# A change to a kernel

A Trainium2 kernel in raw Bass. Each change is traced through the code before it is run; then its result is given, and at the end why.

## The inputs

The reference program's inputs, by name, type and shape:

~~~text
L0_attn_hidden_states: float32 [2, 1024, 256]
L0_attn_Wx: float32 [128, 256]
L0_attn_bx: float32 [128]
L0_attn_Wz: float32 [512, 256]
L0_attn_bz: float32 [512]
L0_attn_conv_w: float32 [512, 1, 4]
L0_attn_conv_b: float32 [512]
L0_attn_WB: float32 [128, 256]
L0_attn_WC: float32 [512, 256]
L0_attn_Wdt_down: float32 [128, 256]
L0_attn_Wdt: float32 [512, 128]
L0_attn_bdt: float32 [512]
L0_attn_A_log: float32 [512, 16]
L0_attn_D: float32 [512]
L0_attn_Wout: float32 [256, 512]
L0_attn_bout: float32 [256]
L0_ffn_gate_kernel: float32 [256, 8]
L0_ffn_w0_kernel: float32 [8, 256, 512]
L0_ffn_w1_kernel: float32 [8, 256, 512]
L0_ffn_wo_kernel: float32 [8, 512, 256]
L0_c: float32 [2, 256]
L0_wmod: float32 [256, 1536]
~~~

## The kernel

This version passes the check below. Parts that the changes do not touch are left out, as marked.

~~~python
import itertools
from contextlib import ExitStack
import numpy as np
import concourse.bass as bass
from concourse import mybir
F32 = mybir.dt.float32
BF16 = mybir.dt.bfloat16
U32 = mybir.dt.uint32
I32 = mybir.dt.int32
ALU = mybir.AluOpType
ACT = mybir.ActivationFunctionType
AX = mybir.AxisListType
P = 128
NB = 2
L = 1024
DM = 256
DIN = 512
DXB = 128
DS = 16
DC = 4
NE = 8
MLP = 512
T = NB * L
NT = T // P
NTB = L // P
KD = DM // P
CH = DIN // P
HF = 512
BLK = P // DS
NG = NB * CH
GS = NG * DS
HC = P // DS
HB = P // (DIN // DXB) // DS
PARTS = 3
KM = MLP // P
LAG = 4
RC = 4
HR = 4
PR = 2
SHARED = (2, 6, 10, 14)
OWN = DS - len(SHARED)
NS = (2 * T - NE) // P + NE
EPS = 1e-5
XW = DM + 5
BX, CB, BDT, DD, BZ, CW, AL = 0, CH, 2 * CH, 3 * CH, 4 * CH, 5 * CH, 5 * CH + CH * DC
NCOL = AL + DIN // BLK
CI8, CIS, CYW, CTRI = P, P + NE, P + NE + NS, P + NE + NS + 2 * P - BLK
SPAIRS = (NS - 3) // 2
RT = T + P
XR = NE * RT + 8 * P
NQ = 4
TQ = NT // NQ
NX = NS - NE
assert NS % 2 and NS - T * 2 // P <= 8
def adaln_mamba_moe(nc, x, cols, rows, consts, sels, cT, wmod, wx, wz, wB, wC, wdd, wdt, wout, gate, w0, w1, wo, out):
    ctx = ExitStack()
    with ctx:
        def sb(name, shape, dt=F32):
            return ctx.enter_context(nc.sbuf_tensor(name, shape, dt))
        def sem(name):
            return ctx.enter_context(nc.semaphore(name))
        xs_dram = nc.dram_tensor("expert_in_scratch", (XR, XW), F32, kind="Internal").ap()
        rows_dram = nc.dram_tensor("mod_rows_scratch", (NB, 4 * DM), F32, kind="Internal").ap()
        B_dram = nc.dram_tensor("B_parts_scratch", (NG, PARTS, 32, L), BF16, kind="Internal").ap()
        A_dram = nc.dram_tensor("A_scratch", (DIN, DS), F32, kind="Internal").ap()
        C_dram = nc.dram_tensor("C_scratch", (NB * DIN, L), F32, kind="Internal").ap()
        du_dram = nc.dram_tensor("du_scratch", (NG, P, L), F32, kind="Internal").ap()
        PS = ctx.enter_context(nc.psum_tensor("PS", [P, 8, HF], F32))
        x_tok = sb("x_tok", [P, NT, DM])
        hT = sb("hT", [P, KD, T])
        uT = sb("uT", [P, NB * CH, L])
# ... lines 72 to 91 left out
        wout0 = sb("wout0", [P, CH, DM])
        w12 = sb("w12", [P, 4, NT])
        posu = sb("posu", [P, 2, NT], U32)
        etab = sb("etab", [P, NS], I32)
        rtab = sb("rtab", [P, NS], I32)
# ... lines 97 to 100 left out
        ptab = sb("ptab", [P, NS], U32)
        nhalf = sb("nhalf", [P, NT])
        spread = sb("spread", [P, L])
        stat = sb("stat", [P, NT, 6])
        mv = sb("mv", [P, NT, 2])
        rstd = sb("rstd", [P, NT])
        Y = sb("Y", [P, NB * CH * L])
        POOL = 2 * NE * KD * MLP + NT * XW
        pool = sb("pool", [P, POOL])
        def carve(area, size):
            at = [0]
            def take(n, dt=F32):
                words = n if dt is not BF16 else n // 2
                a = area[:, at[0]:at[0] + words]
                at[0] += words
                assert at[0] <= size, at[0]
                return a if dt is F32 else a.bitcast(dt)
            return take
        take = carve(Y, NB * CH * L)
# ... lines 120 to 162 left out
        w1_sb = take(NE * KD * MLP).rearrange("p (e k n) -> p e k n", e=NE, k=KD)
        h2row = take(NT * XW).rearrange("p (t n) -> p t n", t=NT)
        take = carve(hT[:, :, :].rearrange("p k n -> p (k n)"), KD * T)
        x2n = take(TQ * DM).rearrange("p (r n) -> p r n", r=TQ)
        h2s = take(2 * KD * P).rearrange("p (r k n) -> p r k n", r=2, k=KD)
        top8 = take(NT * 8).rearrange("p (t n) -> p t n", t=NT)
        i8 = take(NT * 8, U32).rearrange("p (t n) -> p t n", t=NT)
        idx2 = take(NT * 2).rearrange("p (q i t) -> p q i t", q=NQ, i=2)
        lgt = take(NT * NE).rearrange("p (t n) -> p t n", t=NT)
        oh = take(2 * NT * NE).rearrange("p (q i t n) -> p q i t n", q=NQ, i=2, t=TQ)
        ohp = take(2 * NT * NE).rearrange("p (q i t n) -> p q i t n", q=NQ, i=2, t=TQ)
        ohs = take(NT * NE, BF16).rearrange("p (t n) -> p t n", t=NT)
        sums = take(NQ * NE, BF16).rearrange("p (q n) -> p q n", q=NQ)
        gsum = take(NQ * NE).rearrange("p (q n) -> p q n", q=NQ)
        tri = take(P, BF16)
        ones = take(P, BF16)
        onef = take(NE)
        e_rows = take(NE)
        place = take(NT * NE).rearrange("p (t n) -> p t n", t=NT)
        posf = take(2 * NT).rearrange("p (q i t) -> p q i t", q=NQ, i=2)
        cnt = take(NE)
        cnti = take(NE, I32)
# ... lines 185 to 228 left out
        route_step, gap_done, ex_done, max_done, index_done, picked, rank_mm, rank_read, count_mm = (
            sem(n) for n in ("route_step", "gap_done", "ex_done", "max_done", "index_done", "picked", "rank_mm", "rank_read", "count_mm"))
        w01_in, wo_in, sent, xg_in = sem("w01_in"), sem("wo_in"), [sem(f"sent{q}") for q in range(NQ)], [sem("xg_in0"), sem("xg_in1")]
        xT_mm, xT_done, h0_mm, h01_mm, sil_done, inter_done = (sem(n) for n in ("xT_mm", "xT_done", "h0_mm", "h01_mm", "sil_done", "inter_done"))
        iT_mm, iT_done, oe_mm, yo_done = (sem(n) for n in ("iT_mm", "iT_done", "oe_mm", "yo_done"))
        x2_out, noted, meta_done, gsel_done, yo_free, added = (sem(n) for n in ("x2_out", "noted", "meta_done", "gsel_done", "yo_free", "added"))
        col_in = sem("col_in")
        ident_by_in, wdt_in, wz_in, placed_w = (sem(n) for n in ("ident_by_in", "wdt_in", "wz_in", "placed_w"))
        placed, tails_known, ready_known, arrived = sem("placed"), sem("tails_known"), sem("ready_known"), sem("arrived")
        def o_bank(t):
            return (4, 5)[t] if t < 2 else (t - 2) % 4
        def by_place(rows):
            return rows.rearrange("(h b) n -> b h n", h=HC)
        def owned_to(k):
            return k - shared_to(k)
        def shared_to(k):
            return sum(j < k for j in SHARED)
        def pair(bank):
            return PS[:, bank:bank + 2, :].rearrange("p a n -> p (a n)")
# ... lines 248 to 251 left out
        def _(sp):
            wmod_rows = wmod.rearrange("(k p) n -> p k n", p=P)
            def x_rows(q):
                sp.dma_start(x_tok[:, 4 * q:4 * q + 4, :], x_dram[:, 4 * q:4 * q + 4, :]).then_inc(x_in[q], 16)
# ... lines 256 to 286 left out
            def C_to_dram(b, c):
                sp.wait_ge(C_copied, b * CH + c + 2)
                sp.dma_start(C_dram[b * DIN + c * P:b * DIN + c * P + P, :], C_st[:, c % 2, :]).then_inc(C_out[c % 2], 16)
            def taps_of(c):
                for k in range(DC):
                    sp.dma_start(taps[P // DC * k:P // DC * (k + 1), c % 2, :],
                                 x_pad[P // CH * c:P // CH * (c + 1), k:k + L]).then_inc(taps_in[c % 2], 16)
            def du_to_dram(g):
                sp.wait_ge(du_made, g + 1)
                sp.dma_start(du_dram[g], du_st[g % 2]).then_inc(du_out[g % 2], 16)
# ... lines 297 to 321 left out
            def B_of(g2, r):
                sp.dma_start(stk[0:PARTS * 32, r, :],
                             B_dram[bass.ds(g2 * 2 + r, 1)].rearrange("g a i n -> (g a i) n")).then_inc(stk_in[r], 16)
            def du_of(g2, r):
                sp.dma_start(du[:, r, :], du_dram[bass.ds(g2 * 2 + r, 1)].rearrange("g p n -> (g p) n")).then_inc(du_in[r], 16)
            def w0_of(e):
                sp.wait_ge(exp_done, DS * (e + 1))
                sp.dma_start(w0_sb[:, e], w0[e].rearrange("(k p) n -> p k n", p=P)).then_inc(w01_in, 16)
# ... lines 330 to 359 left out
            for e in range(NE):
                sp.dma_start(wo_sb[:, e], wo[e].rearrange("(k p) n -> p k n", p=P)).then_inc(wo_in, 16)
            for q in range(NQ):
                tiles = slice(TQ * q, TQ * q + TQ)
                sp.wait_ge(x2_step, TQ * q + TQ)
                sp.dma_start(out_dram[:, tiles, :], x_tok[:, tiles, :]).then_inc(x2_out, 16)
            def rows_in(first, r):
                sp.dma_start(xg[:, r, :], xs_dram[bass.ds(first, P), :]).then_inc(xg_in[r], 16)
            sp.wait_ge(o_mm, NT)
            sp.wait_ge(ready_known, 1)
            sp.sem_inc(arrived, 1)
            for q in range(NQ - 1):
                sp.wait_ge(sent[q], 16 * 2 * TQ)
            for e in range(NE):
# ... lines 374 to 382 left out
            def row_of(slot):
                return sp.value_load(rtab[0:1, bass.ds(slot, 1)], min_val=0, max_val=XR - P)
            with sp.Fori(NE // 2 - 1, SPAIRS) as s2:
                for r in range(2):
                    first = row_of(s2 * 2 + (r + 2))
                    sp.wait_ge(xT_mm, s2 * 2 + (r + 1))
                    sp.sem_inc(passed, 1)
                    sp.wait_ge(meta_done, s2 * 8 + 4 * (r + 1))
                    rows_in(first, r)
            sp.wait_ge(xT_mm, NS - 2)
            sp.wait_ge(meta_done, 4 * (NS - 2))
            rows_in(row_of(NS - 1), 0)
        @block.tensor
        def _(pe):
# ... lines 397 to 433 left out
            with pe.Fori(0, NB) as b:
                def project(bank, k_chunks, w, rhs, done):
                    for half in range(2):
                        for k in range(k_chunks):
                            m = pe.matmul(PS[:, bank + half, :], w(k), rhs(k, half), start=k == 0, stop=k == k_chunks - 1)
                    m.then_inc(done, 1)
                def h_cols(k, half):
                    return hT[:, k, bass.ds(b * L + half * HF, HF)]
                def x_of():
                    pe.wait_ge(h_done, NB * 4)
                    pe.wait_ge(u_done, b * CH + 2)
                    project(2, KD, lambda k: wx_sb[:, k, :], h_cols, x_mm)
                def conv(c):
                    pe.wait_ge(taps_in[c % 2], b * (64 * CH // 2) + (16 + 64 * (c // 2 + 1)))
                    pe.wait_ge(u_done, b * CH + (c + 1))
                    if c == 1:
                        pe.wait_ge(xpad_done, b + 1)
                    project(2 * (c % 2), 1, lambda k: w_conv[:, c, :],
                            lambda k, half: taps[:, c % 2, HF * half:HF * half + HF], conv_mm)
                def dd_of():
                    pe.wait_ge(dt_free, b * CH + 1)
                    project(4, KD, lambda k: wdd_sb[:, k, :], h_cols, six_mm)
                def B_of():
                    pe.wait_ge(C_copied, b * CH + 1)
                    project(6, KD, lambda k: wB_sb[:, k, :], h_cols, six_mm)
                def dt_of(c):
                    pe.wait_ge(dt_free, b * CH + (c + 1))
                    if c == 0:
                        pe.wait_ge(placed_w, 1)
                    project(4, 1, lambda k: wdt_sb[:, P * c:P * c + P],
                            lambda k, half: dtd[:, HF * half:HF * half + HF], dt_mm)
                def C_of(c):
                    if c == 0:
                        pe.wait_ge(wC_in, 16)
                        pe.wait_ge(six_copied, b * 2 + 2)
                    else:
                        pe.wait_ge(C_copied, b * CH + (c + 1))
                    project(6, KD, lambda k: wC_sb[:, k, P * c:P * c + P], h_cols, C_mm)
# ... lines 472 to 501 left out
            def front(g2, r, k):
# ... lines 503 to 505 left out
                if k - 1 in SHARED:
                    pe.wait_ge(spread_in, g2 * (2 * len(SHARED)) + (r * len(SHARED) + shared_to(k)))
                else:
                    pe.wait_ge(dbu_done, g2 * (2 * OWN) + (r * OWN + owned_to(k) + 1))
                for half in range(2):
                    m = pe.matmul(PS[:, 4 + half, :], sel[0:PARTS * 32, k, :], stk[0:PARTS * 32, r, HF * half:HF * half + HF],
                                  start=True, stop=True)
                m.then_inc(brep_mm, 1)
                if k == DS - 1:
                    pe.wait_ge(brep_mm, n)
                    pe.sem_inc(stk_free, 1)
            def back(g2, r, k):
                if k == 0:
                    pe.wait_ge(yev_done, g2 * 2 + (r + 1))
                    pe.wait_ge(ud_done, g2 * 2 + (r + 1))
                    for half in range(2):
                        pe.matmul(PS[:, 6 + half, :], ident[:, :],
                                  uT[:, bass.ds(g2 * 2 + r, 1), HF * half:HF * half + HF].rearrange("p c n -> p (c n)"),
                                  start=True, stop=False)
                pe.wait_ge(prod_done, g2 * (2 * DS) + (r * DS + k + 1 + RC))
                for half in range(2):
                    m = pe.matmul(PS[:, 6 + half, :], ident[:, :], prod[:, k % PR, HF * half:HF * half + HF],
                                  start=False, stop=k == DS - 1)
                m.then_inc(ysum_done, 1)
            def outward_y(t):
                b, at = t // NTB, t % NTB * P
                if t == 0:
                    pe.wait_ge(folded, 2)
                    pe.wait_ge(gated, CH)
                    pe.wait_ge(dbu_done, 1 + NG * OWN)
                    pe.wait_ge(spread_in, NG * len(SHARED))
                if t in (2, 4):
                    pe.wait_ge(scan_done, 2 + NG * DS - (t == 2))
                if t == NTB:
                    pe.wait_ge(gated, CH * NB)
                if t >= 6:
                    pe.wait_ge(x2_step, t - 3)
                for k in range(CH):
                    m = pe.matmul(PS[:, o_bank(t), 0:DM], uT[:, b * CH + k, at:at + P], (wout0, wout_sb)[b][:, k, :],
                                  start=k == 0, stop=k == CH - 1)
                m.then_inc(o_mm, 1)
            def blocks_of(g2, last):
                for r in range(2):
                    for k in range(DS):
                        if k + LAG < DS:
                            front(g2, r, k + LAG)
                        elif r == 0 or not last:
                            front(g2 + r, 1 - r, k + LAG - DS)
                        ending = last and r == 1 and k >= DS - 3
                        if ending and k == DS - 3:
                            outward_y(0)
                            outward_y(1)
                        back(g2, r, k)
                        if ending:
                            outward_y(k - DS + 5)
            for k in range(LAG):
                front(0, 0, k)
            with pe.Fori(0, NG // 2 - 1) as g2:
                blocks_of(g2, False)
            blocks_of(NG // 2 - 1, True)
            def turn_h2(t):
                pe.wait_ge(h2_rows, t + 1)
                if t >= 2:
                    pe.wait_ge(h2_done, t - 1)
                for k in range(KD):
                    m = pe.transpose(PS[:, 4 + t % 2, P * k:P * k + P], h2row[:, t, P * k:P * k + P], ident[:, :])
                m.then_inc(h2_mm, 1)
            def logits(t):
                q, i = t // TQ, t % TQ
                pe.wait_ge(h2_done, t + 1)
                if q >= 2 and i == 0:
                    pe.wait_ge(rank_read, q - 1)
                for k in range(KD):
                    m = pe.matmul(PS[:, 6 + q % 2, NE * i:NE * i + NE], h2s[:, t % 2, k, :], gate_sb[:, k, :],
                                  start=k == 0, stop=k == KD - 1)
                m.then_inc(g_mm, 1)
            def ranks(q):
                pe.wait_ge(picked, q + 1)
                for i in range(TQ + (q >= NQ - 2)):
                    to = PS[:, 6 + q % 2, P + NE * i:P + NE * i + NE]
                    parts = [(ones, ohs[:, TQ * q + j, :]) for j in range(i)]
                    if q:
                        parts.append((ones, sums[:, q, :]))
                    if i < TQ:
                        parts.append((tri, ohs[:, TQ * q + i, :]))
                    for n, (w, rhs) in enumerate(parts):
                        m = pe.matmul(to, w, rhs, start=n == 0, stop=n == len(parts) - 1)
                m.then_inc(rank_mm, 1)
            for t in range(5, 2 * TQ):
                outward_y(t)
            for q in range(NQ):
                first = TQ * q
                turn_h2(first)
                for t in range(first + 1, first + TQ):
                    turn_h2(t)
                    logits(t - 1)
                logits(first + TQ - 1)
                if q < NQ - 2:
                    outward_y(first + 2 * TQ)
                ranks(q)
                if q < NQ - 2:
                    for t in range(first + 2 * TQ + 1, first + 3 * TQ):
                        outward_y(t)
            def turn(s2, r):
                pe.wait_ge(xg_in[r], s2 * 16 + 16)
                pe.wait_ge(xT_done, s2 * 2 + (r + 1))
                for k in range(KD):
                    m = pe.transpose(PS[:, 0, P * k:P * k + P], xg[:, r, P * k:P * k + P], ident[:, :])
                m.then_inc(xT_mm, 1)
            def expert_of(s2, r):
                return pe.value_load(etab[0:1, bass.ds(s2 * 2 + r, 1)], min_val=0, max_val=NE - 1)
            def hidden(s2, r, e=None):
                if e is None:
                    e = expert_of(s2, r)
                pe.wait_ge(xT_done, s2 * 2 + (r + 2))
                pe.wait_ge(inter_done, s2 * 2 + (r + 1))
                for bank, w, ready in ((2 + 2 * r, w0_sb, h0_mm), (3 + 2 * r, w1_sb, h01_mm)):
                    for k in range(KD):
                        m = pe.matmul(PS[:, bank, :], xgT[:, r, k, :],
                                      w[:, bass.ds(e, 1), k, :].rearrange("p e n -> p (e n)"), start=k == 0, stop=k == KD - 1)
                    m.then_inc(ready, 1)
            def turn_inter(s2, r):
                pe.wait_ge(inter_done, s2 * 2 + (r + 3))
                pe.wait_ge(iT_done, s2 * 2 + (r + 1))
                for k in range(KM):
                    m = pe.transpose(PS[:, 1, P * k:P * k + P], inter[:, r, P * k:P * k + P], ident[:, :])
                m.then_inc(iT_mm, 1)
            def outward(s2, r):
                e = expert_of(s2, r)
                pe.wait_ge(iT_done, s2 * 2 + (r + 2))
                pe.wait_ge(yo_done, s2 * 2 + (r + 1))
                for k in range(KM):
                    m = pe.matmul(PS[:, 6 + r, 0:DM], intT[:, r, k, :],
                                  wo_sb[:, bass.ds(e, 1), k, :].rearrange("p e n -> p (e n)"), start=k == 0, stop=k == KM - 1)
                m.then_inc(oe_mm, 1)
            pe.wait_ge(x2_step, NT)
            pe.wait_ge(w01_in, 16 * 2 * NE)
            pe.wait_ge(wo_in, 16 * NE)
            pe.sem_inc(xT_done, 1)
            pe.sem_inc(inter_done, 2)
            pe.sem_inc(iT_done, 1)
            pe.sem_inc(yo_done, 2)
            turn(0, 0)
            turn(0, 1)
            hidden(0, 0, 0)
            pe.wait_ge(c_over, 1)
            with pe.Fori(0, SPAIRS) as s2:
                for r in range(2):
                    turn(s2 + 1, r)
                    turn_inter(s2, r)
                    hidden(s2 + r, 1 - r)
                    outward(s2, r)
            turn(SPAIRS + 1, 0)
            turn_inter(SPAIRS, 0)
            hidden(SPAIRS, 1)
            outward(SPAIRS, 0)
            turn_inter(SPAIRS, 1)
            hidden(SPAIRS + 1, 0)
            outward(SPAIRS, 1)
            turn_inter(SPAIRS + 1, 0)
            outward(SPAIRS + 1, 0)
        @block.scalar
        def _(act):
            act.dma_start(cT_sb, cT.rearrange("(k p) n -> p k n", p=P)).then_inc(cT_in, 16)
            act.dma_start(ident[:, :], consts[:, 0:P]).then_inc(ident_in, 16)
            act.dma_start(ident_by, by_place(consts[:, 0:P])).then_inc(ident_by_in, 16)
            act.dma_start(col[:, 0:AL], by_place(cols[:, 0:AL])).then_inc(col_in, 16)
            act.dma_start(col[:, AL:NCOL], cols[:, AL:NCOL]).then_inc(col_in, 16)
            act.wait_ge(cT_in, 16)
            act.activation(sc, cT_sb, ACT.Silu).then_inc(silu_c, 1)
            for k in range(KD):
                act.dma_start(wx_sb[:, k, :], wx[P * k:P * k + P, :].rearrange("p (h i s) -> p h i s", i=DIN // DXB, s=DS)[:, :, 0, :]
                              ).then_inc(wa_in, 16)
            act.dma_start(tri_f[:, :], consts[:, CTRI:CTRI + P]).then_inc(small_in, 16)
            act.dma_start(iota8[:, :], consts[:, CI8:CI8 + NE]).then_inc(small_in, 16)
            act.dma_start(iota_s[:, :], consts[:, CIS:CIS + NS]).then_inc(small_in, 16)
            for c in range(CH):
                act.dma_start(bx_rows[HB * DS * c:HB * DS * c + HB * DS, :],
                              cols[:, BX + c:BX + c + 1].rearrange("(h i s) n -> h i s n", h=HB, s=DS)[:, 0],
                              allow_slow_non_contiguous=True).then_inc(bx_in, 16)
            act.wait_ge(w_conv_mm, 1)
            act.activation(w_conv, PS[:, 2, :].rearrange("p (c m) -> p c m", c=CH), ACT.Copy).then_inc(w_conv_done, 1)
            act.wait_ge(mod_step, 2)
            def decay_rates():
                act.wait_ge(acol_in, 16 * CH)
                for n in range(NB):
                    act.activation(negA[:, n, :], acol[:, :, :].rearrange("p c s -> p (c s)"), ACT.Exp).then_inc(col_done, 1)
            def place_columns(dst, src):
                act.activation(dst.rearrange("p (t b h) -> p t b h", b=DS, h=HC),
                               src.rearrange("p (t h b) -> p t b h", b=DS, h=HC), ACT.Copy).then_inc(placed_w, 1)
# ... lines 696 to 710 left out
                def padded():
                    act.wait_ge(x_mm, b + 1)
                    for r in range(2):
                        act.wait_ge(taps_in[r], b * (64 * CH // 2) + 16)
                    act.activation(x_pad[:, DC - 1:DC - 1 + L], pair(2), ACT.Identity, bias=bx_rows[:, :]).then_inc(xpad_done, 1)
                def silu_u(c):
                    act.wait_ge(conv_mm, b * CH + (c + 3))
                    act.activation(uT[:, bass.ds(b * CH + c, 1), :], pair(2 * (c % 2)).unsqueeze(1), ACT.Silu,
                                   bias=col[:, CB + c:CB + c + 1]).then_inc(u_done, 1)
                def softplus_in(c):
                    act.wait_ge(dt_mm, b * CH + (c + 1))
                    act.wait_ge(sp_min, b * CH + (c + 1))
                    act.activation(spa[:, c % 2, :], pair(4), ACT.Abs, bias=bdt2[:, c:c + 1]).then_inc(sp_abs, 1)
                    act.activation(delta[:, bass.ds(b * CH + c, 1), :], pair(4).unsqueeze(1),
                                   ACT.Relu, bias=bdt2[:, c:c + 1]).then_inc(dt_free, 1)
                    act.wait_ge(sp_abs, b * CH + (c + 1))
                    act.activation(spa[:, c % 2, :], spa[:, c % 2, :], ACT.Exp, scale=-1.0).then_inc(sp_exp, 1)
                def ln_w(c):
                    act.wait_ge(sp_w, b * CH + (c + 1))
                    act.activation(spl[:, c % 2, :], spw[:, c % 2, :], ACT.Ln).then_inc(sp_ln, 1)
# ... lines 731 to 751 left out
            def spread_rows():
                act.wait_ge(sels_in, 16)
                for j in range(HB):
                    act.activation(sel[0:PARTS * 32].rearrange("p s (b j q) -> p j s b q", j=HB, b=DS)[:, j],
                                   state_rows[0:PARTS * 32, DS * j:DS * j + DS].unsqueeze(2).unsqueeze(3)
                                   .broadcast_to([PARTS * 32, DS, DS, HC // HB]), ACT.Copy).then_inc(sel_done, 1)
# ... lines 758 to 771 left out
            def decays(g2, r, k):
                n = r * DS + k
                act.wait_ge(scan_done, g2 * (2 * DS) + (n + 1))
                act.activation(pair(2 * (k % 2)).unsqueeze(1),
                               delta[:, bass.ds(g2 * 2 + r, 1), :], ACT.Exp,
                               scale=decay[:, bass.ds(g2 * (2 * DS) + n, 1)]).then_inc(exp_done, 1)
            def spread_B(g2, r, k):
                act.wait_ge(brep_mm, g2 * (2 * DS) + (r * DS + k + 1))
                act.activation(spread[:, :], pair(4), ACT.Copy).then_inc(spread_in, 1)
            def leave(g2, r):
                act.wait_ge(ysum_done, g2 * (2 * DS) + ((r + 1) * DS + RC))
                act.sem_inc(passed, 1)
                act.activation(uT[:, bass.ds(g2 * 2 + r, 1), :], pair(6).unsqueeze(1),
                               ACT.Copy).then_inc(yev_done, 1)
            def skip(g2, r):
                chunk = uT[:, bass.ds(g2 * 2 + r, 1), :]
                act.activation(chunk, chunk, ACT.Copy, scale=Dcol[:, bass.ds(g2 * 2 + r, 1)]).then_inc(ud_done, 1)
            def decays_of(g2, first):
                for r in range(2):
                    for k in range(DS):
                        decays(g2, r, k)
                        if k == 1:
                            skip(g2, r)
                        if k + 1 in SHARED:
                            spread_B(g2, r, k + 1)
                        if k == LAG - 1 and not (first and r == 0):
                            leave(g2 - (1 - r), 1 - r)
            decays_of(0, True)
# ... lines 800 to 802 left out
            def take_h2(t):
                act.wait_ge(h2_mm, t + 1)
                if t >= 2:
                    act.wait_ge(g_mm, t - 1)
                act.activation(h2s[:, t % 2], PS[:, 4 + t % 2, 0:DM].rearrange("p (k n) -> p k n", k=KD), ACT.Copy).then_inc(h2_done, 1)
            def gap_exp(q):
                tiles = slice(TQ * q, TQ * q + TQ)
                act.wait_ge(gap_done, q + 1)
                act.activation(w12[:, 1, tiles], w12[:, 0, tiles], ACT.Exp).then_inc(ex_done, 1)
            for q in range(NQ):
                for t in range(TQ * q, TQ * q + TQ):
                    take_h2(t)
                gap_exp(q)
            def take_rows(s2, r):
                act.wait_ge(xT_mm, s2 * 2 + (r + 1))
                act.wait_ge(h01_mm, s2 * 2 + (r + 1))
                act.activation(xgT[:, r], PS[:, 0, 0:DM].rearrange("p (k n) -> p k n", k=KD),
                               ACT.Copy).then_inc(xT_done, 1)
            def silu_h(s2, r):
                act.wait_ge(h0_mm, s2 * 2 + (r + 1))
                act.wait_ge(inter_done, s2 * 2 + (r + 1))
                act.activation(sil[:, r, :], PS[:, 2 + 2 * r, :], ACT.Silu).then_inc(sil_done, 1)
# ... lines 825 to 836 left out
        def _(dve):
            dve.wait_ge(ident_by_in, 16)
            dve.tensor_reduce(heads, ident_by.rearrange("p (h i s) -> p h s i", h=HB, s=DS), AX.X, ALU.add).then_inc(heads_done, 1)
            def measured_x(q):
                dve.wait_ge(x_in[q], 16)
                for t in range(4 * q, 4 * q + 4):
                    dve.bn_stats(stat[:, t, :], x_tok[:, t, :]).then_inc(stat_done, 1)
            def gathered_x(b):
                for t in range(NTB * b, NTB * b + NTB):
                    dve.wait_ge(stat_done, t + 1)
                    dve.bn_aggr(mv[:, t, :], stat[:, t, :]).then_inc(aggr_done, 1)
            def normal_x(b):
                dve.wait_ge(rstd_done, b * 2 + 2)
                for j in range(2):
                    if b:
                        dve.wait_ge(turned, (b - 1) * 2 + (j + 1))
                    for t in range(4):
                        at = b * NTB + (4 * j + t)
                        dve.tensor_scalar(xn[:, j, t, :], x_tok[:, at, :], mv[:, at, 0:1],
                                          rstd[:, at:at + 1], ALU.subtract, ALU.mult).then_inc(xn_done, 1)
# ... lines 857 to 905 left out
                def one_plus(c):
                    dve.wait_ge(sp_exp, b * CH + (c + 1))
                    dve.tensor_scalar(spw[:, c % 2, :], spa[:, c % 2, :], 1.0, None, ALU.add).then_inc(sp_w, 1)
                def rounding(c):
                    dve.wait_ge(sp_ln, b * CH + (c + 1))
                    dve.scalar_tensor_tensor(spw[:, c % 2, :], spw[:, c % 2, :], -1.0, spa[:, c % 2, :],
                                             ALU.add, ALU.subtract).then_inc(sp_k, 1)
                def delta_of(c):
                    dve.wait_ge(sp_k, b * CH + (c + 1))
                    dve.tensor_tensor(spl[:, c % 2, :], spl[:, c % 2, :], spw[:, c % 2, :], ALU.subtract).then_inc(sp_sub, 1)
                    dve.wait_ge(sp_sub, b * CH + (c + 1))
                    dve.tensor_tensor(spl[:, c % 2, :], spl[:, c % 2, :], spa[:, c % 2, :], ALU.min).then_inc(sp_min, 1)
                    dve.wait_ge(sp_min, b * CH + (c + 3))
                    dve.wait_ge(dt_free, b * CH + (c + 2))
                    chunk = delta[:, bass.ds(b * CH + c, 1), :]
                    dve.tensor_tensor(chunk, spl[:, c % 2:c % 2 + 1, :], chunk, ALU.add).then_inc(delta_done, 1)
                def copy_C(c):
                    dve.wait_ge(C_mm, b * CH + (c + 1))
                    dve.wait_ge(C_out[c % 2], b * 32 + 16 * (c // 2 + 1))
                    dve.tensor_copy(C_st[:, c % 2, :], pair(6)).then_inc(C_copied, 1)
# ... lines 926 to 960 left out
            def drive(g2, r, k):
                n = r * DS + k
                if k == 0:
                    dve.wait_ge(du_in[r], g2 * 16 + 16)
                dve.wait_ge(brep_mm, g2 * (2 * DS) + (n + 1))
                dve.wait_ge(scan_done, g2 * (2 * DS) + (n + 1))
                dve.tensor_tensor(dbu[:, owned_to(k) % 2, :], pair(4), du[:, r, :], ALU.mult).then_inc(dbu_done, 1)
            def scan(g2, r, k):
                n = r * DS + k
                dve.wait_ge(exp_done, g2 * (2 * DS) + (n + 1))
                if k in SHARED:
                    driven = spread[:, :]
                    dve.wait_ge(shared_done, g2 * (2 * len(SHARED)) + (r * len(SHARED) + shared_to(k) + 1))
                else:
                    driven = dbu[:, owned_to(k) % 2, :]
                    dve.wait_ge(dbu_done, g2 * (2 * OWN) + (r * OWN + owned_to(k) + 2))
# ... lines 977 to 979 left out
            def driven_of(g2, last):
                for r in range(2):
                    for k in range(1, DS):
                        if k not in SHARED:
                            drive(g2, r, k)
                        scan(g2, r, k - 1)
                    if r == 0 or not last:
                        drive(g2 + r, 1 - r, 0)
                    scan(g2, r, DS - 1)
# ... lines 989 to 993 left out
            def step(ins):
                ins.then_inc(route_step, 1)
                route[0] += 1
            def settled():
                dve.wait_ge(route_step, route[0])
            def route_tables():
                dve.wait_ge(prod_done, RC + NG * DS)
                step(dve.tensor_copy(tri, tri_f[:, :]))
                step(dve.memset(ones, 1.0))
                step(dve.memset(onef, 1.0))
                step(dve.tensor_scalar(e_rows, iota8[:, :], float(RT), None, ALU.mult))
                step(dve.tensor_copy(ef[:, 0:NE], iota8[:, :]))
                step(dve.tensor_copy(etab[:, 0:NE], iota8[:, :]))
                settled()
                step(dve.tensor_scalar(own_row, e_rows, since[:, :], float(T), ALU.subtract, ALU.add))
            def added_y(t):
                dve.wait_ge(o_mm, t + 1)
                dve.tensor_tensor(x_tok[:, t, :], PS[:, o_bank(t), 0:DM], x_tok[:, t, :], ALU.add).then_inc(x2_step, 1)
            def measured(t):
                dve.wait_ge(x2_step, t + 1)
                dve.bn_stats(stat[:, t, :], x_tok[:, t, :]).then_inc(stat2_done, 1)
            def gathered(t):
                dve.wait_ge(stat2_done, t + 1)
                dve.bn_aggr(mv[:, t, :], stat[:, t, :]).then_inc(aggr2_done, 1)
            def centre(t):
                if t >= TQ:
                    dve.wait_ge(h2_rows, t - TQ + 1)
                dve.wait_ge(aggr2_done, t + 1)
                dve.scalar_tensor_tensor(x2n[:, t % TQ, :], x_tok[:, t, :], mv[:, t, 0:1], grow[:, t // NTB, 2, :],
                                         ALU.subtract, ALU.mult).then_inc(centred, 1)
            def h2_of(t):
                dve.wait_ge(centred, t + 1)
                dve.wait_ge(rstd2_done, 2 * (t // TQ) + 2)
                dve.scalar_tensor_tensor(h2row[:, t, 0:DM], x2n[:, t % TQ, :], rstd[:, t:t + 1], grow[:, t // NTB, 3, :],
                                         ALU.mult, ALU.add).then_inc(h2_rows, 1)
            def pick(q):
                tiles = slice(TQ * q, TQ * q + TQ)
                dve.wait_ge(g_mm, TQ * q + TQ)
                step(dve.tensor_copy(lgt[:, tiles, :].rearrange("p t n -> p (t n)"), PS[:, 6 + q % 2, 0:TQ * NE]))
                settled()
                for t in range(TQ * q, TQ * q + TQ):
                    dve.max(top8[:, t, :], lgt[:, t, :]).then_inc(max_done, 1)
                for t in range(TQ * q, TQ * q + TQ):
                    dve.wait_ge(max_done, t + 1)
                    dve.max_index(i8[:, t, :], top8[:, t, :], lgt[:, t, :]).then_inc(index_done, 1)
                dve.tensor_tensor(w12[:, 0, tiles], top8[:, tiles, 1], top8[:, tiles, 0], ALU.subtract).then_inc(gap_done, 1)
                dve.wait_ge(index_done, TQ * q + TQ)
                step(dve.tensor_copy(idx2[:, q].rearrange("p i t -> p t i"), i8[:, tiles, 0:2]))
                settled()
                step(dve.tensor_tensor(oh[:, q], iota8[:, :].unsqueeze(1).unsqueeze(1).broadcast_to([P, 2, TQ, NE]),
                                       idx2[:, q].unsqueeze(3).broadcast_to([P, 2, TQ, NE]), ALU.is_equal))
                settled()
                step(dve.tensor_tensor(ohs[:, tiles, :], oh[:, q, 0], oh[:, q, 1], ALU.add))
                settled()
                dve.sem_inc(picked, 1)
                if q < NQ - 1:
                    step(dve.tensor_reduce(gsum[:, q, :], ohs[:, tiles, :].rearrange("p t n -> p n t"), AX.X, ALU.add))
                    settled()
                    if q:
                        step(dve.tensor_tensor(sums[:, q + 1, :], sums[:, q, :], gsum[:, q, :], ALU.add))
                    else:
                        step(dve.tensor_copy(sums[:, q + 1, :], gsum[:, q, :]))
            def weights(q):
                tiles = slice(TQ * q, TQ * q + TQ)
                dve.wait_ge(ex_done, q + 1)
                step(dve.tensor_scalar(w12[:, 2, tiles], w12[:, 1, tiles], 1.0, None, ALU.add))
                step(dve.tensor_copy(h2row[:, tiles, DM + 2], idx2[:, q, 0, :]))
                settled()
                step(dve.reciprocal(w12[:, 2, tiles], w12[:, 2, tiles]))
                settled()
                step(dve.tensor_tensor(h2row[:, tiles, DM + 4], w12[:, 1, tiles], w12[:, 2, tiles], ALU.mult))
                settled()
                step(dve.tensor_tensor(h2row[:, tiles, DM + 3], w12[:, 2, tiles], h2row[:, tiles, DM + 4], ALU.subtract))
            def place_of(q):
                tiles = slice(TQ * q, TQ * q + TQ)
                dve.wait_ge(rank_mm, q + 1)
                step(dve.tensor_tensor(place[:, tiles, :], PS[:, 6 + q % 2, P:P + TQ * NE].rearrange("p (t n) -> p t n", n=NE),
                                       e_rows.unsqueeze(1).broadcast_to([P, TQ, NE]), ALU.add))
                settled()
                dve.sem_inc(rank_read, 1)
                step(dve.tensor_tensor(ohp[:, q], oh[:, q], place[:, tiles, :].unsqueeze(1).broadcast_to([P, 2, TQ, NE]), ALU.mult))
                settled()
                step(dve.tensor_reduce(posf[:, q], ohp[:, q], AX.X, ALU.add))
                settled()
                step(dve.tensor_copy(posu[:, :, tiles], posf[:, q]))
                settled()
                dve.sem_inc(placed, 1)
                if q == NQ - 2:
                    step(dve.tensor_scalar(late, PS[:, 6 + q % 2, P + TQ * NE:P + TQ * NE + NE], float(P), 1.0,
                                           ALU.is_lt, ALU.add))
                    settled()
                    dve.tensor_copy(ready[:, :], late).then_inc(ready_known, 1)
            def gate_y(c):
                dve.wait_ge(yev_done, 1 + c + 1)
                dve.tensor_tensor(uT[:, c, :], uT[:, c, :], szT[:, c, :], ALU.mult).then_inc(gated, 1)
            def residual(q):
                first = TQ * q
                added_y(first)
                for t in range(first + 1, first + TQ):
                    added_y(t)
                    measured(t - 1)
                measured(first + TQ - 1)
                for t in range(first, first + TQ):
                    gathered(t)
            def normal_h2(q):
                for t in range(TQ * q, TQ * q + TQ):
                    centre(t)
                if q == 0:
                    dve.wait_ge(ysum_done, RC + NG * DS)
                for t in range(TQ * q, TQ * q + TQ):
                    h2_of(t)
            residual(0)
            route_tables()
            normal_h2(0)
            gate_y(NG - 1)
            for q in range(NQ):
                if q < NQ - 1:
                    residual(q + 1)
                pick(q)
                weights(q)
                place_of(q)
                if q < NQ - 1:
                    normal_h2(q + 1)
            step(dve.tensor_copy(cnt, PS[:, 6 + (NQ - 1) % 2, P + TQ * NE:P + TQ * NE + NE]))
            settled()
            dve.tensor_tensor(tail_row[:, :], cnt, own_row, ALU.add).then_inc(tails_known, 1)
            step(dve.tensor_scalar(cnti, cnt, -1.0, 0.0, ALU.add, ALU.max))
            dve.wait_ge(tails_known, 1)
            settled()
            step(dve.tensor_scalar(cnti, cnti, 7, None, ALU.arith_shift_right))
            settled()
            step(dve.tensor_copy(cnt, cnti))
            settled()
            step(dve.tensor_tensor_scan(off, onef, cnt, 0.0, ALU.mult, ALU.add))
            step(dve.tensor_scalar(fall, cnt, float(-P), float(RT), ALU.mult, ALU.add))
            settled()
            step(dve.tensor_tensor(reach, iota_s[:, 0:NX].unsqueeze(1).broadcast_to([P, NE, NX]),
                                   off.unsqueeze(2).broadcast_to([P, NE, NX]), ALU.is_ge))
            settled()
            step(dve.tensor_reduce(ef[:, NE:NS], reach.rearrange("p j s -> p s j"), AX.X, ALU.add))
            settled()
            step(dve.tensor_scalar(etab[:, NE:NS], ef[:, NE:NS], float(NE - 1), None, ALU.min))
            step(dve.tensor_tensor(reach, reach, fall.unsqueeze(2).broadcast_to([P, NE, NX]), ALU.mult))
            settled()
            step(dve.tensor_reduce(rf, reach.rearrange("p j s -> p s j"), AX.X, ALU.add))
            settled()
            step(dve.scalar_tensor_tensor(rf, iota_s[:, 1:NX + 1], float(P), rf, ALU.mult, ALU.add))
            settled()
            step(dve.tensor_copy(rtab[:, NE:NS], rf))
            dve.drain().then_inc(c_over, 1)
            def gate_h(s2, r):
                dve.wait_ge(sil_done, s2 * 2 + (r + 1))
                dve.wait_ge(h01_mm, s2 * 2 + (r + 3))
                dve.wait_ge(iT_mm, s2 * 2 + (r + 1))
                dve.tensor_tensor(inter[:, r, :], sil[:, r, :], PS[:, 3 + 2 * r, :], ALU.mult).then_inc(inter_done, 1)
            def take_inter(s2, r):
                dve.wait_ge(iT_mm, s2 * 2 + (r + 3))
                dve.wait_ge(oe_mm, s2 * 2 + (r + 1))
                dve.tensor_copy(intT[:, r].rearrange("p k n -> p (k n)"), PS[:, 1, :]).then_inc(iT_done, 1)
            def noted_of(s2, r):
                slot = bass.ds(s2 * 2 + r, 1)
                dve.wait_ge(xg_in[r], s2 * 16 + 16)
                dve.tensor_scalar(wsel[:, slot], xg[:, r, DM + 2:DM + 3], ef[:, slot], xg[:, r, DM + 3:DM + 4],
                                  ALU.is_equal, ALU.mult).then_inc(meta_done, 1)
                dve.tensor_copy(btab[:, slot], xg[:, r, DM + 1:DM + 2]).then_inc(meta_done, 1)
                dve.tensor_scalar(ptab[:, slot], xg[:, r, DM:DM + 1], -1.0, float(T), ALU.mult, ALU.add).then_inc(meta_done, 1)
                dve.wait_ge(meta_done, s2 * 8 + (4 * r + 1))
                dve.tensor_tensor(wtab[:, slot], wsel[:, slot], xg[:, r, DM + 4:DM + 5], ALU.add).then_inc(meta_done, 1)
            def leave(s2, r):
                slot = bass.ds(s2 * 2 + r, 1)
                dve.wait_ge(meta_done, s2 * 8 + 4 * (r + 1))
                dve.wait_ge(yo_done, s2 * 2 + (r + 1))
                dve.scalar_tensor_tensor(gsel[:, r, :], grow[:, 1, 1, :], btab[:, slot], grow[:, 0, 1, :],
                                         ALU.mult, ALU.add).then_inc(gsel_done, 1)
                dve.wait_ge(gsel_done, s2 * 2 + (r + 1))
                dve.wait_ge(oe_mm, s2 * 2 + (r + 3))
                dve.wait_ge(yo_free, s2 * 2 + (r + 1))
                dve.scalar_tensor_tensor(yo[:, r, :], PS[:, 6 + r, 0:DM], wtab[:, slot], gsel[:, r, :],
                                         ALU.mult, ALU.mult).then_inc(yo_done, 1)
            dve.tensor_tensor(grow[:, 1, 1, :], grow[:, 1, 1, :], grow[:, 0, 1, :], ALU.subtract).then_inc(regated, 1)
            dve.wait_ge(c_over, 1)
            dve.wait_ge(regated, 1)
            dve.sem_inc(iT_mm, 2)
            dve.sem_inc(oe_mm, 2)
            noted_of(0, 0)
            noted_of(0, 1)
            gate_h(0, 0)
            with dve.Fori(0, SPAIRS) as s2:
                for r in range(2):
                    take_inter(s2, r)
                    noted_of(s2 + 1, r)
                    gate_h(s2 + r, 1 - r)
                    leave(s2, r)
            take_inter(SPAIRS, 0)
            noted_of(SPAIRS + 1, 0)
            gate_h(SPAIRS, 1)
            leave(SPAIRS, 0)
            take_inter(SPAIRS, 1)
            gate_h(SPAIRS + 1, 0)
            leave(SPAIRS, 1)
            take_inter(SPAIRS + 1, 0)
            leave(SPAIRS + 1, 0)
        @block.gpsimd
        def _(gp):
            gp.memset(nhalf[:, :], -0.5).then_inc(nhalf_done, 1)
            gp.wait_ge(nhalf_done, 1)
            for b in range(NB):
                half = slice(NTB * b, NTB * b + NTB)
                gp.wait_ge(aggr_done, NTB * b + NTB)
                gp.tensor_scalar(rstd[:, half], mv[:, half, 1], EPS, None, ALU.add).then_inc(rstd_done, 1)
                gp.wait_ge(rstd_done, 2 * b + 1)
                gp.tensor_tensor(rstd[:, half], rstd[:, half], nhalf[:, half], ALU.pow).then_inc(rstd_done, 1)
            for g in range(NG):
                gp.wait_ge(delta_done, g + 1)
                gp.wait_ge(u_done, 2 + g + 1)
                if g == 1:
                    gp.wait_ge(rows_out, 16)
                if g >= 2:
                    gp.wait_ge(du_out[g % 2], 16 * (g // 2))
                gp.tensor_tensor(du_st[g % 2], delta[:, g, :], uT[:, g, :], ALU.mult).then_inc(du_made, 1)
            def weigh(g2, r, k):
                n = r * DS + k
                gp.wait_ge(scan_done, g2 * (2 * DS) + (n + 3))
                gp.wait_ge(crep_in[k % RC], g2 * (2 * DS // RC * 16) + (n // RC + 1) * 16)
                gp.wait_ge(ysum_done, g2 * (2 * DS) + (n + RC - PR + 1))
                gp.tensor_tensor(prod[:, k % PR, :], hst[:, k % HR, :], crep[:, k % RC, :], ALU.mult).then_inc(prod_done, 1)
            def gate_y(g2, r):
                chunk = bass.ds(g2 * 2 + r, 1)
                gp.wait_ge(yev_done, g2 * 2 + (r + 2))
                gp.sem_inc(passed, 1)
                gp.tensor_tensor(uT[:, chunk, :], uT[:, chunk, :], szT[:, chunk, :], ALU.mult).then_inc(gated, 1)
            def weighed_of(g2, first):
                for r in range(2):
                    for k in range(DS):
                        if k + 2 in SHARED:
                            share(g2, r, k + 2)
                        weigh(g2, r, k)
                        if k == RC + 2 and not (first and r == 0):
                            gate_y(g2 - (1 - r), 1 - r)
            def share(g2, r, k):
                gp.wait_ge(du_in[r], g2 * 16 + 16)
                gp.wait_ge(spread_in, g2 * (2 * len(SHARED)) + (r * len(SHARED) + shared_to(k) + 1))
                gp.tensor_tensor(spread[:, :], spread[:, :], du[:, r, :], ALU.mult).then_inc(shared_done, 1)
            gp.sem_inc(ysum_done, RC)
            weighed_of(0, True)
            with gp.Fori(1, NG // 2) as g2:
                weighed_of(g2, False)
            def rstd_of(q):
                tiles = slice(TQ * q, TQ * q + TQ)
                gp.wait_ge(aggr2_done, TQ * q + TQ)
                gp.tensor_scalar(rstd[:, tiles], mv[:, tiles, 1], EPS, None, ALU.add).then_inc(rstd2_done, 1)
                gp.wait_ge(rstd2_done, 2 * q + 1)
                gp.tensor_tensor(rstd[:, tiles], rstd[:, tiles], nhalf[:, tiles], ALU.pow).then_inc(rstd2_done, 1)
            def send(q, part):
                for t, i in list(itertools.product(range(TQ * q, TQ * q + TQ), range(2)))[part]:
                    gp.indirect_dma_start(out=xs_dram, out_offset=bass.IndirectOffsetOnAxis(ap=posu[:, i, t:t + 1], axis=0),
                                          in_=h2row[:, t, :], in_offset=None).then_inc(sent[q], 16)
            rstd_of(0)
            gp.wait_ge(ysum_done, RC + NG * DS)
            gp.memset(h2row[:, 0:NTB, DM + 1], 0.0)
            gp.memset(h2row[:, NTB:NT, DM + 1], 1.0).then_inc(noted, 1)
            gp.tensor_scalar(h2row[:, :, DM], iota_s[:, 0:NT], float(-P), since[:, :], ALU.mult, ALU.add).then_inc(noted, 1)
            rstd_of(1)
            gp.wait_ge(noted, 2)
            for q in range(NQ):
                gp.wait_ge(placed, q + 1)
                if q < NQ - 2:
                    send(q, slice(0, 3))
                    rstd_of(q + 2)
                    send(q, slice(3, 2 * TQ))
                else:
                    send(q, slice(0, 2 * TQ))
            gp.wait_ge(tails_known, 1)
            for e in range(NE):
                gp.indirect_dma_start(out=xs_dram, out_offset=bass.IndirectOffsetOnAxis(ap=tail_row[:, e:e + 1], axis=0),
                                      in_=zrow[:, :], in_offset=None).then_inc(sent[NQ - 1], 16)
            gp.wait_ge(sent[NQ - 1], 16 * (2 * TQ + NE))
            gp.sem_inc(arrived, 1)
            gp.wait_ge(x2_out, 16 * 4)
            gp.sem_inc(yo_free, 2)
            for slot in range(NS):
                gp.wait_ge(yo_done, 2 + slot + 1)
                if slot:
                    gp.wait_ge(added, 16 * slot)
                    gp.sem_inc(yo_free, 1)
                gp.indirect_dma_start(out=out, out_offset=bass.IndirectOffsetOnAxis(ap=ptab[:, slot:slot + 1], axis=0),
                                      in_=yo[:, slot % 2, :], in_offset=None, bounds_check=T - 1, oob_is_err=False,
                                      compute_op=ALU.add).then_inc(added, 16)
            gp.wait_ge(added, 16 * NS)
def kernel(**inputs):
    import numpy as _np
    import concourse.bacc as _bacc
    from concourse import mybir as _mybir
    from concourse.bass_utils import run_bass_kernel_spmd as _run
    a = {k[3:]: _np.asarray(v) for k, v in inputs.items()}
    at = {k.replace("attn_", ""): v for k, v in a.items()}
    def by_channel(v):
        v = v.reshape(CH, P, -1)
        return v.transpose(1, 0, 2).reshape(P, -1)
    def repeated(v):
        v = v.reshape(DXB // DS, 1, DS, -1)
        return _np.broadcast_to(v, (DXB // DS, DIN // DXB, DS, v.shape[-1])).reshape(DIN, -1)
    cols = _np.concatenate([by_channel(repeated(at["bx"])), by_channel(at["conv_b"]), by_channel(at["bdt"]),
                            by_channel(at["D"]), by_channel(at["bz"]), by_channel(at["conv_w"].reshape(DIN, DC)),
                            at["A_log"].reshape(DIN // BLK, BLK, DS).transpose(2, 1, 0).reshape(P, -1)], axis=1)
    rows = _np.broadcast_to(at["bout"][None], (P, DM))
    consts = _np.zeros((P, CTRI + P), _np.float32)
    consts[:, :P] = _np.eye(P)
    consts[:, CI8:CI8 + NE] = _np.arange(NE)
    consts[:, CIS:CIS + NS] = _np.arange(NS)
    consts[_np.arange(P), CYW + P - BLK + _np.arange(P) % BLK] = 1
    consts[:, CTRI:] = _np.triu(_np.ones((P, P)), 1)
    sels = _np.zeros((32 * PARTS, 4, P), _np.float32)
    m = _np.arange(P)
    for part in range(PARTS):
        for j in range(4):
            sels[32 * part + BLK * j + m % BLK, j, m] = 1
    arrays = {
        "x": at["hidden_states"].reshape(T, DM), "cols": cols, "rows": rows, "consts": consts, "sels": sels.reshape(96, -1),
        "cT": a["c"].T, "wmod": a["wmod"], "wx": repeated(at["Wx"]).T, "wz": at["Wz"].T, "wB": at["WB"].T, "wC": at["WC"].T,
        "wdd": at["Wdt_down"].T, "wdt": at["Wdt"].T, "wout": at["Wout"].T, "gate": a["ffn_gate_kernel"],
        "w0": a["ffn_w0_kernel"], "w1": a["ffn_w1_kernel"], "wo": a["ffn_wo_kernel"],
    }
    nc = _bacc.Bacc("TRN2", target_bir_lowering=False, num_devices=1)
    args, feeds = [], {}
    for name, v in arrays.items():
        v = _np.ascontiguousarray(v)
        feeds[f"in_{name}"] = v
        args.append(nc.dram_tensor(f"in_{name}", v.shape, _mybir.dt.from_np(v.dtype), kind="ExternalInput").ap())
    args.append(nc.dram_tensor("out", (T, DM), _mybir.dt.float32, kind="ExternalOutput").ap())
    adaln_mamba_moe(nc, *args)
    r = _run(nc, [feeds], core_ids=[0])
    return r.results[0]["out"].reshape(NB, L, DM)
~~~

## The check

Each version is built for the chip and then run in the instruction-level simulator with its race detector on. The run must end, and the outputs must be finite and agree with the reference within bounds. A version can fail by a data race, a semaphore race, a deadlock, NaN or inf, wrong values, a read of memory that it has not written, or a refusal by the build. The simulator fills memory that was never written with NaN and refuses most reads of bytes that still belong to an earlier tile.

## Change 1, to the kernel above

~~~diff
--- before.py
+++ after.py
@@ -591,20 +591,26 @@
                     for n, (w, rhs) in enumerate(parts):
                         m = pe.matmul(to, w, rhs, start=n == 0, stop=n == len(parts) - 1)
                 m.then_inc(rank_mm, 1)
-            for t in range(5, 2 * TQ):
-                outward_y(t)
-            for q in range(NQ):
+            def scored(q):
                 first = TQ * q
                 turn_h2(first)
                 for t in range(first + 1, first + TQ):
                     turn_h2(t)
                     logits(t - 1)
                 logits(first + TQ - 1)
-                if q < NQ - 2:
-                    outward_y(first + 2 * TQ)
+            outward_y(TQ + 1)
+            for q in range(NQ):
+                scored(q)
+                if q == 0:
+                    outward_y(TQ + 2)
+                elif q == 1:
+                    outward_y(3 * TQ)
                 ranks(q)
-                if q < NQ - 2:
-                    for t in range(first + 2 * TQ + 1, first + 3 * TQ):
+                if q == 0:
+                    for t in range(TQ + 3, 3 * TQ):
+                        outward_y(t)
+                elif q == 1:
+                    for t in range(3 * TQ + 1, NT):
                         outward_y(t)
             def turn(s2, r):
                 pe.wait_ge(xg_in[r], s2 * 16 + 16)
@@ -1106,7 +1112,21 @@
             route_tables()
             normal_h2(0)
             gate_y(NG - 1)
-            for q in range(NQ):
+            for t in (TQ, TQ + 1):
+                added_y(t)
+            for t in (TQ, TQ + 1):
+                measured(t)
+            pick(0)
+            weights(0)
+            place_of(0)
+            added_y(TQ + 2)
+            added_y(TQ + 3)
+            measured(TQ + 2)
+            measured(TQ + 3)
+            for t in range(TQ, 2 * TQ):
+                gathered(t)
+            normal_h2(1)
+            for q in range(1, NQ):
                 if q < NQ - 1:
                     residual(q + 1)
                 pick(q)
@@ -1253,16 +1273,20 @@
             gp.memset(h2row[:, 0:NTB, DM + 1], 0.0)
             gp.memset(h2row[:, NTB:NT, DM + 1], 1.0).then_inc(noted, 1)
             gp.tensor_scalar(h2row[:, :, DM], iota_s[:, 0:NT], float(-P), since[:, :], ALU.mult, ALU.add).then_inc(noted, 1)
+            gp.wait_ge(noted, 2)
+            gp.wait_ge(placed, 1)
+            send(0, slice(0, 1))
             rstd_of(1)
-            gp.wait_ge(noted, 2)
-            for q in range(NQ):
+            send(0, slice(1, 6))
+            rstd_of(2)
+            send(0, slice(6, 2 * TQ))
+            gp.wait_ge(placed, 2)
+            send(1, slice(0, 3))
+            rstd_of(3)
+            send(1, slice(3, 2 * TQ))
+            for q in range(2, NQ):
                 gp.wait_ge(placed, q + 1)
-                if q < NQ - 2:
-                    send(q, slice(0, 3))
-                    rstd_of(q + 2)
-                    send(q, slice(3, 2 * TQ))
-                else:
-                    send(q, slice(0, 2 * TQ))
+                send(q, slice(0, 2 * TQ))
             gp.wait_ge(tails_known, 1)
             for e in range(NE):
                 gp.indirect_dma_start(out=xs_dram, out_offset=bass.IndirectOffsetOnAxis(ap=tail_row[:, e:e + 1], axis=0),
~~~

### Trace

1. Hunks in order.
 - PE: the quarter body becomes `scored(q)`. Only `outward_y(5)` now precedes `scored(0)`. `outward_y(6)` comes before `ranks(0)` and 7..11 after it; 12 comes before `ranks(1)` and 13..15 after it. Touches banks 0-7, `o_mm`, `h2_mm`, `g_mm`, `rank_mm`.
 - DVE: q = 0 is unrolled: `added_y` 4, 5, `measured` 4, 5, `pick(0)`, `weights(0)`, `place_of(0)`, `added_y` 6, 7, `measured` 6, 7, `gathered` 4..7, `normal_h2(1)`. The loop then starts at 1. Touches `x_tok`, `stat`, `mv`, `x2_step`, `stat2_done`, `aggr2_done`.
 - Pool: `noted` and `placed` 1 are waited before `rstd_of(1)`. Sends of quarter 0 split 1/5/2 and of quarter 1 split 3/5, with `rstd_of(2)` and `rstd_of(3)` in between. Touches `rstd`, `rstd2_done`, `sent`.

2. Are all tiles still produced once, in `o_mm` order? With TQ = 4, the last block calls 0, 1, 2, 3, 4. The new code calls 5, then 6, then `range(7, 12)`, then 12, then `range(13, 16)`. That is 16 calls in ascending order, so `o_mm >= t + 1` still names tile t. DVE adds 0..3, 4, 5, 6, 7, then `residual(2)` gives 8..11 and `residual(3)` 12..15. `x2_step` is ascending too.

3. Output banks: `o_bank` gives 4, 5, 0, 1, 2, 3 for tiles 0..5, then 0, 1, 2, 3 for 6..9, repeating. Tile 6 overwrites bank 0 of tile 2 and waits `x2_step >= 3`, which is added_y(2). Tile 9 overwrites bank 3 of tile 5 and waits 6. Tile 15 overwrites bank 1 of tile 11 and waits 12. Each wait names exactly the evacuation of its own bank.

4. Banks 4 and 5: the transposes now run before tiles 6 and 7, so the `x2_step` waits of those no longer precede `turn_h2(0)`. Could the transpose strike bank 4 while added_y(0) reads it? `turn_h2(0)` waits `h2_rows >= 1`. `h2_of(0)` follows `residual(0)`, in which `measured(0)` to `measured(3)` waited `x2_step` 1..4. Tiles 0 and 1 have left both banks, and the edge comes through `h2_rows`. Later turns wait `h2_done >= t - 1`.

5. Banks 6 and 7: `logits(0)` writes bank 6, earlier the scan sum. It waits `h2_done >= 1`, which ACT raises after its last `leave` in a strict FIFO queue. The tail of ACT's scan (three lines) is not printed, and neither it nor this wait changed. DVE's `normal_h2(0)` also waits `ysum_done, RC + NG * DS` before the rows that feed turn_h2(0). `ranks(0)` waits `picked >= 1`, raised after the copy from bank 6 has settled. `logits(8)` returns to bank 6 and waits `rank_read >= 1`; `logits(12)` waits 2. The protocol is intact.

6. Quarter 0 for a cycle. DVE's added_y(5) needs `o_mm >= 6`: PE has issued `outward_y(5)` before scored(0), with no wait at t = 5. `pick(0)` needs `g_mm >= 4`: PE's four turns need `h2_rows` 1..4, given by normal_h2(0) earlier on DVE, and ACT's take_h2 0..3 need only `h2_mm` and `g_mm` up to 2. `weights(0)` needs `ex_done` 1, after `gap_done` 1 in pick(0). `place_of(0)` needs `rank_mm` 1; PE stands at outward_y(6) needing `x2_step >= 3`, already 6, then ranks(0) needing `picked` 1. No one waits backwards.

7. After place_of(0): added_y(6) needs `o_mm` 7, issued before ranks(0). added_y(7) needs 8; outward_y(7) waits `x2_step >= 4`, already 6. PE tile 8 waits `gated >= 8` and `x2_step >= 5`: seven from Pool plus DVE's `gate_y(7)`, issued before added_y(4). Tile 10 waits 7 and tile 11 waits 8, from added_y(6) and (7), neither of which needs those tiles. This stretch drains.

8. Does Pool now hold up DVE? `normal_h2(1)` reaches h2_of(4), which waits `rstd2_done >= 4`. Pool waits `noted` 2 and `placed` 1, issues one send, then rstd_of(1) waits `aggr2_done >= 8`. `placed` 1 was raised in place_of(0), and gathered(7) precedes normal_h2(1) on DVE. Had the old DVE order stood, the placed wait would still come before normal_h2(1). The suspicion closes on that program order.

9. Middle trip q = 1: residual(2) needs `o_mm` 9..12; PE issues 8..11 before scored(1). scored(1) needs `h2_rows` 5..8 from normal_h2(1), and ACT has passed gap_exp(0). place_of(1) needs `rank_mm` 2, after outward_y(12), which waits `x2_step >= 9`, met in residual(2). normal_h2(2) waits `rstd2_done >= 6`; rstd_of(2) sits behind sends that carry no semaphore wait, and needs `aggr2_done` 12, given by residual(2).

10. q = 2: residual(3) needs `o_mm` 13..16; tiles 13..15 wait `x2_step` 10..12, all met. normal_h2(3) waits 8; rstd_of(3) follows `placed` 2 from place_of(1) and needs `aggr2_done` 16. q = 3: pick(3) needs `g_mm` 16 after those rows; ranks(3) follows. The end is reached, and DVE then reads `cnt` from bank 7 after `rank_mm` 4.

11. Same-engine reads on DVE: measured(4) waits `x2_step >= 5`, and measured(6) waits 7. `gathered(t)` waits `stat2_done >= t + 1`; statistics are issued as 4, 5, 6, 7, so the values name the right tiles. centre(4) waits `h2_rows >= 1` before reusing `x2n` slot 0. `stat`, `mv` and `rstd` have separate columns per tile. Nothing is read ahead of its wait.

12. Data sent by Pool: slices 0:1, 1:6, 6:8 cover eight parts, and 0:3, 3:8 cover eight, so `sent[q]` reaches 128 as SP expects. The first send reads `h2row` tile 0: columns DM and DM+1 are closed by `noted` 2. Columns 0:DM are closed by pick(0)'s `g_mm` wait, which came through PE's `h2_rows` wait. DM+2..DM+4 come from `weights(0)`, settled in place_of before `placed`. The first memset has no increment of its own; the later Pool instructions that raise `noted` follow it over the same partitions, hence on the same cores, and each core takes its share in order.

13. Earlier writes into aliased areas: weights(0) now precedes the adds of tiles 6 and 7. It writes `h2row` columns in `pool` and scratch in `hT`. The `ysum_done` wait in normal_h2(0) and the `prod_done` wait in route_tables stay ahead. `uT` is read by later outward tiles, but no quarter step writes it except gate_y(7), ordered by `gated`. SP's waits before the `wo` loads are left out and nothing is inferred from them; the printed `o_mm`, `x2_step` and `ready_known` waits keep their meanings.

14. Weighing: no operand, shape or allocation is new, so the build has nothing fresh to refuse. The riskiest moved access is `turn_h2(0)` into bank 4 ahead of tiles 6 and 7; `pe.wait_ge(h2_rows, t + 1)` closes it. The riskiest wait is Pool's `placed` 1 before rstd_of(1), closed because place_of(0) precedes normal_h2(1). The forecast is that the version passes, with the small remainder on the unprinted SP lines.

Verdict before the run: it passes the check (chance of passing: 90 in 100).

### Result

The version passed the check. It also gave the right result on a Trainium2 chip.

## Why change 1 passed

A near version deadlocked:

~~~text
DeadlockException: Deadlock detected!
simulate(): machine quiescent with 55 timeline(s) still parked — deadlock:
  core 0 I-1757: parked on SemWait { wait: SyncWait { sync_type: semaphore, id: 212, ant_name: Some("picked"), wait_mode: sem_ge_imm, wait_value: Some(2), wait_reg: None }, receive_overhead_ns: 29 }
  core 0 I-2991: parked on SemWait 
~~~

From that version to this one:

~~~diff
--- before.py
+++ after.py
@@ -604,12 +604,12 @@
                 if q == 0:
                     outward_y(TQ + 2)
-                elif q < NQ - 1:
-                    outward_y((q + 1) * TQ)
+                elif q == 1:
+                    outward_y(3 * TQ)
                 ranks(q)
                 if q == 0:
-                    for t in range(TQ + 3, 2 * TQ):
+                    for t in range(TQ + 3, 3 * TQ):
                         outward_y(t)
-                elif q < NQ - 1:
-                    for t in range((q + 1) * TQ + 1, (q + 2) * TQ):
+                elif q == 1:
+                    for t in range(3 * TQ + 1, NT):
                         outward_y(t)
             def turn(s2, r):
~~~

For q = 1 and q = 2, `DVE` keeps `residual(q + 1)` ahead of `pick(q)`. `residual(2)` adds tiles 8..11 and waits `o_mm` up to 12, and only then can `pick(1)` raise `picked` to 2. `ranks(1)` on PE waits for exactly that value, so tiles 9..11 must be issued before it. The line that secures this is `for t in range(TQ + 3, 3 * TQ):`, which issues 7..11 after `ranks(0)` and before `scored(1)`. Likewise `for t in range(3 * TQ + 1, NT):` issues 13..15 before `ranks(2)`, as `residual(3)` needs `o_mm` 16.

The near version issued only tile 7 after `ranks(0)`, then tile 8, then `ranks(1)`, and left 9..11 behind it. DVE stopped at `o_mm >= 10` inside `residual(2)`, while PE stopped at `picked >= 2`. The message prints that second wait, `picked` with value 2. The DVE half follows from the code, because the message is cut off at its second entry. The same cycle stood at q = 2 in the near version, where tiles 13..15 followed `ranks(2)`; that one was not run, since q = 1 stopped first.

The rule comes from the code: each engine takes its waits in program order, so a producer placed behind a wait for a flag that its own consumer raises only after it has that product never issues.

The trace in hindsight. The forecast was right. Step 9 decided it, with "PE issues 8..11 before scored(1)"; step 10 does the same for tiles 13..15, and steps 6 and 7 clear quarter 0. One statement is false, without effect on the verdict: step 13 says that `weights(0)` writes scratch in `hT`, but it writes only `w12`, a tensor of its own, and columns of `h2row`; the scratch in `hT` is written by `pick` and `place_of`. Step 14 named the bank 4 transpose and Pool's `placed` wait as the riskiest places, while the near version broke on the `o_mm` and `picked` order closed in step 9. Steps 5 and 13 touch left-out lines (the tail of ACT's scan and SP's waits before the `wo` loads) and say so. The passing run shows no deadlock or reported race there, and the chip run gave the right result.

To carry over. When tiles of work are moved around a handshake between two in-order engines, list for each trip the highest count the consumer needs before it raises its flag, and check that the producer issues that many before it waits for the flag.
